# A change to a kernel

A Trainium2 kernel in raw Bass. Each change is traced through the code before it is run; then its result is given, and at the end why.

## The kernel

This version passes the check below.

~~~python
import concourse.bass as bass
from concourse import mybir
from contextlib import ExitStack
FP32 = mybir.dt.float32
FP32R = mybir.dt.float32r
INT32 = mybir.dt.int32
ALU = mybir.AluOpType
ACT = mybir.ActivationFunctionType
P = 128
B = 512
D = 128
F = 27
FP = 32
NCTX = 16
NPAIR = F * (F - 1) // 2
H1, H2 = 512, 256
J1, J2 = H1 // P, H2 // P
NL = F - 1
CH = B // P
NS = 4
NQ = P // NS
GB = 2
GRAM_M = 32 * (NS - 1) + F - 1
GF = 4
N_PICK = 9
PICK_LOW = 5
SPLIT = 15
TABLE_ROWS = 1250
RING = 10
ACT_HOT = 2
KT = 3
LOW = range(1, SPLIT)
HIGH = range(SPLIT, F)
LOW_STEPS = (len(LOW) + 3) // 4
HIGH_ROWS = [SPLIT + KT * g + KT - 1 for g in range(4)]
def high_place(n):
    return divmod(n - SPLIT, KT)
def low_place(n):
    return (n - 1) % 4, (n - 1) // 4
def pack_free_rows():
    free = [[32 - HIGH_ROWS[g], 32 * g + HIGH_ROWS[g], t] for g in range(4) for t in range(KT)]
    slots = {}
    for n in reversed(LOW):
        room = min((f for f in free if f[0] >= n), key=lambda f: f[0])
        slots[n] = (room[1], room[2])
        room[0] -= n
        room[1] += n
    ctx, row = [], 0
    for room in sorted(free, key=lambda f: -f[0]):
        k = min(room[0], NCTX - row)
        if k > 0:
            ctx.append((row, k, room[1], room[2]))
            row += k
    return slots, ctx
LOW_AT, CTX_AT = pack_free_rows()
def plan_features(rows):
    order = sorted(range(F), key=lambda f: (rows[f], f))
    picked, gathered = sorted(order[:N_PICK]), sorted(order[N_PICK:])
    n_low = SPLIT - PICK_LOW
    return picked[:PICK_LOW] + gathered[:n_low] + gathered[n_low:] + picked[PICK_LOW:]
PICK_POS = list(range(PICK_LOW)) + list(range(F - N_PICK + PICK_LOW, F))
GATHER_POS = range(PICK_LOW, F - N_PICK + PICK_LOW)
LOW_GROUPS = [range(a, min(a + GF, SPLIT)) for a in range(PICK_LOW, SPLIT, GF)]
GROUPS = LOW_GROUPS + [range(a, min(a + GF, GATHER_POS[-1] + 1)) for a in range(SPLIT, GATHER_POS[-1] + 1, GF)]
QSTEP = 8
QB = QSTEP // GB
GRAMS = [(c, q0) for c in range(CH) for q0 in range(0, NQ, QSTEP)]
GRAMS_OF_CHUNK = NQ // QSTEP
def turns(chunk, first=0, end=len(GROUPS)):
    return [("turn", chunk, k) for k in range(first, end)]
def grams(chunk, first=0, end=GRAMS_OF_CHUNK):
    return [("gram", chunk * GRAMS_OF_CHUNK + i) for i in range(first, end)]
STEPS = [("pick", i) for i in range(6)] + turns(0) + [("pick", i) for i in range(6, N_PICK)]
STEPS += grams(0) + turns(1) + grams(1) + [("layer1", 0)] + [("layer2", 0), ("layer3", 0)] + turns(2)
STEPS += grams(2) + turns(3, 0, 3) + [("layer1", 1), ("layer2", 1), ("layer3", 1)]
STEPS += turns(3, 3) + grams(3, 0, 2) + [("layer1", 2)] + grams(3, 2) + [("layer2", 2), ("layer3", 2)]
STEPS += [("layer1", 3), ("layer2", 3), ("layer3", 3)]
FILLS = [s for s in STEPS if s[0] in ("pick", "turn")]
def fill_evicted(fill):
    kind = FILLS[fill][0]
    return kind, sum(1 for s in FILLS[:fill + 1] if s[0] == kind)
def turns_evicted(chunk, k):
    return 1 + [s for s in FILLS if s[0] == "turn"].index(("turn", chunk, k))
def build(nc, ids, ids_t, tables, feature, ctx_t, w1, w1_low, b1, w2, b2, w3, out):
    with ExitStack() as stack:
        def sbuf(name, shape, dt=FP32):
            return stack.enter_context(nc.sbuf_tensor(name, shape, dt))
        def psum(name, shape):
            return stack.enter_context(nc.psum_tensor(name, shape, FP32))
        def sem(name):
            return stack.enter_context(nc.semaphore(name))
        picked = [tables[feature[pos]] for pos in PICK_POS]
        blocks = [-(-t.shape[0] // P) for t in picked]
        parts = [t.shape[0] // b for t, b in zip(picked, blocks)]
        assert all(p * b == t.shape[0] for p, b, t in zip(parts, blocks, picked))
        first_block = [sum(blocks[:i]) for i in range(N_PICK + 1)]
        max_blocks = max(blocks)
        spread = P - 16
        idx = sbuf("idx", [P, CH, F], INT32)
        ids_all = sbuf("ids_all", [P, N_PICK, B], INT32)
        row_of = {b: sbuf(f"row_of_{b}", [P, b]) for b in sorted(set(blocks))}
        minus_row = {b: sbuf(f"minus_row_{b}", [P, b]) for b in sorted(set(blocks))}
        table = sbuf("table", [P, 2, max_blocks, D])
        table_hi = sbuf("table_hi", [P, 2, max_blocks, D], FP32R)
        table_lo = sbuf("table_lo", [P, 2, max_blocks, D], FP32R)
        hot = sbuf("hot", [P, RING, B], FP32R)
        distance = sbuf("distance", [P, B])
        ident = sbuf("ident", [P, P])
        rows = sbuf("rows", [P, CH, len(GATHER_POS), D])
        emb = sbuf("emb", [P, CH, NQ, NS, FP])
        z = sbuf("z", [P, KT, B])
        z_low = sbuf("z_low", [P, LOW_STEPS, B])
        w1s = sbuf("w1s", [P, KT, H1])
        w2s = sbuf("w2s", [P, J1, H2])
        w3s = sbuf("w3s", [P, J2])
        b1s = sbuf("b1s", [P, J1])
        b2s = sbuf("b2s", [P, J2])
        h1 = sbuf("h1", [P, 2, J1, P])
        h2 = sbuf("h2", [P, 2, J2, P])
        y = sbuf("y", [1, B])
        turn_bank = [psum(f"turn_bank_{i}", [P, GF, P]) for i in range(2)]
        gram = psum("gram", [P, 2 * GB, 512])
        hidden = [psum(f"hidden_{i}", [P, 4, P]) for i in range(2)]
        low_w1 = table[:, :, :, :].rearrange("p a b d -> p (a b d)")[:, 0:LOW_STEPS * H1]
        ids_in = sem("ids_in")
        first_ids_in = sem("first_ids_in")
        other_ids_in = sem("other_ids_in")
        table_in = [sem(f"table_in_{i}") for i in range(2)]
        gathered = [[sem(f"gathered_{c}_{k}") for k in range(len(GROUPS))] for c in range(CH)]
        rows_numbered = sem("rows_numbered")
        rows_negated = sem("rows_negated")
        ident_zeroed = sem("ident_zeroed")
        ident_made = sem("ident_made")
        emb_zeroed = sem("emb_zeroed")
        z_zeroed = sem("z_zeroed")
        hi_written = sem("hi_written")
        lo_written = sem("lo_written")
        hot_dve = sem("hot_dve")
        hot_act = sem("hot_act")
        distance_written = sem("distance_written")
        hot_used = sem("hot_used")
        weights_in = sem("weights_in")
        turned = sem("turned")
        emb_act = sem("emb_act")
        emb_dve = sem("emb_dve")
        gram_done = sem("gram_done")
        z_dve = sem("z_dve")
        z_act = sem("z_act")
        low_moved = [sem(f"low_moved_{c}") for c in range(CH - 1)]
        low_w1_in = sem("low_w1_in")
        l1_done = sem("l1_done")
        h1_written = sem("h1_written")
        l2_done = sem("l2_done")
        h2_written = sem("h2_written")
        l3_done = sem("l3_done")
        y_written = sem("y_written")
        out_stored = sem("out_stored")
        n_weight_dmas = 5 + len(CTX_AT)
        block = stack.enter_context(nc.Block())
        def act_blocks(i):
            return range(blocks[i] - ACT_HOT, blocks[i])
        def hot_slot(i, k):
            return (first_block[i] + k) % RING
        def gram_quadrants(i):
            return range(0, 3) if i % 2 else range(0, 2)
        def evict_gram(copy, i, quadrants):
            c, q0 = GRAMS[i]
            bank = (i % 2) * GB
            for s in quadrants:
                src = gram[32 * s:32 * s + 32, bank:bank + GB, 0:QB * NS * NL].rearrange(
                    "p k (q s n) -> p k q s n", q=QB, s=NS)[:, :, :, s, :]
                col = c * P + s * NQ + q0
                for g in range(4):
                    steps = len(range(1 + g, SPLIT, 4))
                    dst = z_low[32 * g:32 * g + SPLIT - 1, 0:steps, col:col + QSTEP]
                    copy(dst.rearrange("p t (k q) -> p k q t", k=GB), src[0:SPLIT - 1, :, :, g:g + 4 * steps - 3:4])
                    first = SPLIT + KT * g - 1
                    dst = z[32 * g:32 * g + HIGH_ROWS[g], :, col:col + QSTEP]
                    last = copy(dst.rearrange("p t (k q) -> p k q t", k=GB),
                                src[0:HIGH_ROWS[g], :, :, first:first + KT])
            return last
        @block.sync
        def _(sp):
            def load_table(i):
                if i >= 2:
                    sp.wait_ge(lo_written, i - 1)
                view = picked[i].rearrange("(p b) d -> p b d", b=blocks[i])
                for a, e in ((0, spread), (spread, parts[i])):
                    sp.dma_start(table[a:e, i % 2, 0:blocks[i], :], view[a:e, :, :]).then_inc(table_in[i % 2], 16)
            sp.dma_start(idx[:, :, :], ids.rearrange("(c p) f -> p c f", p=P)).then_inc(ids_in, 16)
            sp.dma_start(ids_all[:, 0, :], ids_t[0:1, 0:B].to_broadcast([P, B])).then_inc(first_ids_in, 16)
            load_table(0)
            sp.dma_start(ids_all[:, 1:N_PICK, :].rearrange("p i b -> p (i b)"),
                         ids_t[0:1, B:N_PICK * B].to_broadcast([P, (N_PICK - 1) * B])).then_inc(other_ids_in, 16)
            for i in range(1, N_PICK):
                load_table(i)
            sp.dma_start(w1s[:, :, :], w1).then_inc(weights_in, 16)
            sp.dma_start(w2s[:, :, :], w2.rearrange("(t p) n -> p t n", p=P)).then_inc(weights_in, 16)
            sp.dma_start(w3s[:, :], w3).then_inc(weights_in, 16)
            sp.dma_start(b1s[:, :], b1).then_inc(weights_in, 16)
            sp.dma_start(b2s[:, :], b2).then_inc(weights_in, 16)
            sp.wait_ge(z_zeroed, 2)
            for row, k, part, t in CTX_AT:
                sp.dma_start(z[part:part + k, t, :], ctx_t[row:row + k, :]).then_inc(weights_in, 16)
            sp.wait_ge(lo_written, N_PICK)
            sp.dma_start(low_w1, w1_low).then_inc(low_w1_in, 16)
            for c in range(CH - 1):
                sp.wait_ge(z_dve, GRAMS_OF_CHUNK * (c + 1))
                sp.wait_ge(z_act, GRAMS_OF_CHUNK * (c + 1))
                cols = slice(c * P, (c + 1) * P)
                for n in LOW:
                    g, t = low_place(n)
                    part, kt = LOW_AT[n]
                    sp.dma_start(z[part:part + n, kt, cols], z_low[32 * g:32 * g + n, t, cols]).then_inc(
                        low_moved[c], 16)
            sp.wait_ge(y_written, CH)
            sp.dma_start(out, y[:, :]).then_inc(out_stored, 16)
            sp.wait_ge(out_stored, 16)
        @block.gpsimd
        def _(pool):
            for b in row_of:
                nc.gpsimd.iota(row_of[b][:, :], pattern=[[1, b]], base=0, channel_multiplier=b,
                               allow_small_or_imprecise_dtypes=True).then_inc(rows_numbered, 1)
            nc.gpsimd.memset(ident[:, :], 0.0).then_inc(ident_zeroed, 1)
            pool.wait_ge(ident_zeroed, 1)
            nc.gpsimd.affine_select(out=ident[:, :], in_=ident[:, :], compare_op=ALU.not_equal, fill=1.0,
                                    base=0, pattern=[[-1, P]], channel_multiplier=1).then_inc(ident_made, 1)
            pool.wait_ge(ids_in, 16)
            for c in range(CH):
                for k, group in enumerate(GROUPS):
                    for pos in group:
                        f = feature[pos]
                        pool.indirect_dma_start(
                            out=rows[:, c, pos - PICK_LOW, :], out_offset=None, in_=tables[f][:, :],
                            in_offset=bass.IndirectOffsetOnAxis(ap=idx[:, c, f:f + 1], axis=0),
                        ).then_inc(gathered[c][k], 16)
        @block.vector
        def _(dve):
            def make_hot(i):
                dve.wait_ge(other_ids_in if i else first_ids_in, 16)
                n = parts[i]
                for k in range(blocks[i]):
                    if k in act_blocks(i):
                        continue
                    if first_block[i] + k >= RING:
                        dve.wait_ge(hot_used, first_block[i] + k - RING + 1)
                    nc.vector.tensor_scalar(hot[0:n, hot_slot(i, k), :], ids_all[0:n, i, :],
                                            row_of[blocks[i]][0:n, k:k + 1], None, ALU.is_equal).then_inc(hot_dve, 1)
            def split_low(i):
                n = parts[i]
                dve.wait_ge(hi_written, i + 1)
                if i >= 2:
                    dve.wait_ge(hot_used, first_block[i - 1])
                nc.vector.tensor_tensor(table_lo[0:n, i % 2, 0:blocks[i], :], table[0:n, i % 2, 0:blocks[i], :],
                                        table_hi[0:n, i % 2, 0:blocks[i], :].bitcast(FP32),
                                        ALU.subtract).then_inc(lo_written, 1)
            dve.wait_ge(rows_numbered, len(row_of))
            for b in row_of:
                nc.vector.tensor_scalar(minus_row[b][:, :], row_of[b][:, :], -1.0, None,
                                        ALU.mult).then_inc(rows_negated, 1)
            make_hot(0)
            split_low(0)
            split_low(1)
            for step in STEPS:
                if step[0] == "pick":
                    i = step[1]
                    if i + 1 < N_PICK:
                        make_hot(i + 1)
                    if i + 2 < N_PICK:
                        split_low(i + 2)
                    if i == N_PICK - 4:
                        nc.vector.memset(z[:, :, :], 0.0).then_inc(z_zeroed, 1)
                        nc.vector.memset(z_low[:, :, (CH - 1) * P:B], 0.0).then_inc(z_zeroed, 1)
                    if i == N_PICK - 2:
                        nc.vector.memset(emb[:, :, :, :, F:FP].rearrange("p c q s f -> p (c q s) f"),
                                         0.0).then_inc(emb_zeroed, 1)
                elif step[0] == "turn":
                    _, c, k = step
                    group = GROUPS[k]
                    fill = FILLS.index(step)
                    dve.wait_ge(turned, turns_evicted(c, k))
                    nc.vector.tensor_copy(
                        emb[:, c, :, :, group[0]:group[-1] + 1],
                        turn_bank[fill % 2][:, 0:len(group), :].rearrange("p f (s q) -> p q s f", s=NS),
                    ).then_inc(emb_dve, 1)
                elif step[0] == "gram":
                    if step[1] == 0:
                        dve.wait_ge(z_zeroed, 2)
                    dve.wait_ge(gram_done, step[1] + 1)
                    evict_gram(nc.vector.tensor_copy, step[1], gram_quadrants(step[1])).then_inc(z_dve, 1)
        @block.scalar
        def _(act):
            def split_high(i):
                n = parts[i]
                act.wait_ge(table_in[i % 2], 32 * (i // 2 + 1))
                if i >= 2:
                    act.wait_ge(hot_used, first_block[i - 1])
                nc.scalar.copy(table_hi[0:n, i % 2, 0:blocks[i], :], table[0:n, i % 2, 0:blocks[i], :]).then_inc(
                    hi_written, 1)
            def make_hot(i):
                n = parts[i]
                act.wait_ge(other_ids_in if i else first_ids_in, 16)
                for k in act_blocks(i):
                    made = ACT_HOT * i + k - act_blocks(i)[0]
                    if first_block[i] + k >= RING:
                        act.wait_ge(hot_used, first_block[i] + k - RING + 1)
                    if made >= 1:
                        act.wait_ge(hot_act, made)
                    nc.scalar.activation(distance[0:n, :], ids_all[0:n, i, :], ACT.Abs,
                                         bias=minus_row[blocks[i]][0:n, k:k + 1]).then_inc(distance_written, 1)
                    act.wait_ge(distance_written, made + 1)
                    nc.scalar.activation(hot[0:n, hot_slot(i, k), :], distance[0:n, :], ACT.Relu,
                                         bias=1.0, scale=-1.0).then_inc(hot_act, 1)
            act.wait_ge(rows_negated, len(row_of))
            split_high(0)
            make_hot(0)
            split_high(1)
            for step in STEPS:
                if step[0] == "pick":
                    i = step[1]
                    fill = FILLS.index(step)
                    if i + 1 < N_PICK:
                        make_hot(i + 1)
                    act.wait_ge(hot_used, first_block[i + 1])
                    nc.scalar.copy(
                        emb[:, :, :, :, PICK_POS[i]],
                        turn_bank[fill % 2][:, :, :].rearrange("p c (s q) -> p c q s", s=NS)).then_inc(emb_act, 1)
                    if i + 2 < N_PICK:
                        split_high(i + 2)
                elif step[0] == "gram":
                    if step[1] == 0:
                        act.wait_ge(z_zeroed, 2)
                    act.wait_ge(gram_done, step[1] + 1)
                    evict_gram(nc.scalar.copy, step[1], range(gram_quadrants(step[1])[-1] + 1, NS)).then_inc(z_act, 1)
                elif step[0] == "layer1":
                    c = step[1]
                    if c == 0:
                        act.wait_ge(weights_in, 16 * n_weight_dmas)
                    for j in range(J1):
                        if j % 2 == 0:
                            act.wait_ge(l1_done, 2 * c + j // 2 + 1)
                        last = nc.scalar.activation(h1[:, c % 2, j, :], hidden[j // 2][:, j % 2, :], ACT.Relu,
                                                    bias=b1s[:, j:j + 1])
                    last.then_inc(h1_written, 1)
                elif step[0] == "layer2":
                    c = step[1]
                    for j in range(J2):
                        act.wait_ge(l2_done, 2 * c + j + 1)
                        last = nc.scalar.activation(h2[:, c % 2, j, :], hidden[j][:, 2, :], ACT.Relu,
                                                    bias=b2s[:, j:j + 1])
                    last.then_inc(h2_written, 1)
                elif step[0] == "layer3":
                    c = step[1]
                    act.wait_ge(l3_done, c + 1)
                    nc.scalar.copy(y[:, c * P:(c + 1) * P], hidden[0][0:1, 3, :]).then_inc(y_written, 1)
        @block.tensor
        def _(pe):
            def wait_bank(fill):
                if fill >= 2:
                    kind, count = fill_evicted(fill - 2)
                    if kind == "pick":
                        pe.wait_ge(emb_act, count)
                    else:
                        pe.wait_ge(emb_dve, count)
            pe.wait_ge(ident_made, 1)
            for step in STEPS:
                if step[0] == "pick":
                    i = step[1]
                    fill = FILLS.index(step)
                    wait_bank(fill)
                    pe.wait_ge(lo_written, i + 1)
                    n = parts[i]
                    bank = turn_bank[fill % 2][:, :, :].rearrange("p c s -> p (c s)")
                    dve_blocks = blocks[i] - ACT_HOT
                    for k in range(blocks[i]):
                        if k in act_blocks(i):
                            pe.wait_ge(hot_act, ACT_HOT * i + k - dve_blocks + 1)
                        else:
                            pe.wait_ge(hot_dve, first_block[i] - ACT_HOT * i + k + 1)
                        nc.tensor.matmul(bank, table_hi[0:n, i % 2, k, :], hot[0:n, hot_slot(i, k), :],
                                         start=(k == 0), stop=False)
                        last = nc.tensor.matmul(bank, table_lo[0:n, i % 2, k, :], hot[0:n, hot_slot(i, k), :],
                                                start=False, stop=(k == blocks[i] - 1))
                        last.then_inc(hot_used, 1)
                elif step[0] == "turn":
                    _, c, k = step
                    group = GROUPS[k]
                    fill = FILLS.index(step)
                    wait_bank(fill)
                    pe.wait_ge(gathered[c][k], 16 * len(group))
                    for pos in group:
                        last = nc.tensor.transpose(turn_bank[fill % 2][:, pos - group[0], :],
                                                   rows[:, c, pos - PICK_LOW, :], ident[:, :])
                    last.then_inc(turned, 1)
                elif step[0] == "gram":
                    i = step[1]
                    c, q0 = GRAMS[i]
                    if i == 0:
                        pe.wait_ge(emb_zeroed, 1)
                        pe.wait_ge(emb_act, N_PICK)
                    if i >= 2:
                        pe.wait_ge(z_dve, i - 1)
                        pe.wait_ge(z_act, i - 1)
                    pe.wait_ge(emb_dve, turns_evicted(c, len(GROUPS) - 1))
                    for k in range(GB):
                        for qq in range(QB):
                            q = q0 + k * QB + qq
                            last = nc.tensor.matmul(
                                gram[0:GRAM_M, (i % 2) * GB + k, qq * NS * NL:(qq + 1) * NS * NL],
                                emb[:, c, q, :, :].rearrange("p s f -> p (s f)")[:, 0:GRAM_M],
                                emb[:, c, q, :, 1:F], start=True, stop=True)
                    last.then_inc(gram_done, 1)
                elif step[0] == "layer1":
                    c = step[1]
                    cols = slice(c * P, (c + 1) * P)
                    if c == 0:
                        pe.wait_ge(weights_in, 16 * n_weight_dmas)
                    else:
                        pe.wait_ge(y_written, c)
                    pe.wait_ge(z_dve, GRAMS_OF_CHUNK * (c + 1))
                    pe.wait_ge(z_act, GRAMS_OF_CHUNK * (c + 1))
                    terms = [(w1s[:, t, :], z[:, t, cols]) for t in range(KT)]
                    if c < CH - 1:
                        pe.wait_ge(low_moved[c], 16 * len(LOW))
                    else:
                        pe.wait_ge(low_w1_in, 16)
                        terms += [(low_w1[:, t * H1:(t + 1) * H1], z_low[:, t, cols]) for t in range(LOW_STEPS)]
                    for j in range(J1):
                        for t, (w, x) in enumerate(terms):
                            last = nc.tensor.matmul(hidden[j // 2][:, j % 2, :], w[:, j * P:(j + 1) * P], x,
                                                    start=(t == 0), stop=(t == len(terms) - 1))
                        if j % 2 == 1:
                            last.then_inc(l1_done, 1)
                elif step[0] == "layer2":
                    c = step[1]
                    pe.wait_ge(h1_written, c + 1)
                    for j in range(J2):
                        for t in range(J1):
                            last = nc.tensor.matmul(hidden[j][:, 2, :], w2s[:, t, j * P:(j + 1) * P],
                                                    h1[:, c % 2, t, :], start=(t == 0), stop=(t == J1 - 1))
                        last.then_inc(l2_done, 1)
                elif step[0] == "layer3":
                    c = step[1]
                    pe.wait_ge(h2_written, c + 1)
                    for t in range(J2):
                        last = nc.tensor.matmul(hidden[0][0:1, 3, :], w3s[:, t:t + 1],
                                                h2[:, c % 2, t, :], start=(t == 0), stop=(t == J2 - 1))
                    last.then_inc(l3_done, 1)
def kernel(**inputs):
    import numpy as _np
    import concourse.bacc as _bacc
    from concourse import mybir as _mybir
    from concourse.bass_utils import run_bass_kernel_spmd as _run
    nc = _bacc.Bacc("TRN2", target_bir_lowering=False, num_devices=1)
    arrays = {}
    def dram(name, a):
        a = _np.ascontiguousarray(a)
        arrays[f"in_{name}_dram"] = a
        return nc.dram_tensor(f"in_{name}_dram", a.shape, _mybir.dt.from_np(a.dtype), kind="ExternalInput").ap()
    ids = dram("ids", inputs["ids"])
    tables = [dram(f"tbl_{f}", inputs[f"tbl_{f}"]) for f in range(F)]
    feature = plan_features([t.shape[0] for t in tables])
    ids_t = dram("ids_t", _np.asarray(inputs["ids"]).T[[feature[pos] for pos in PICK_POS]].reshape(1, N_PICK * B))
    ctx_t = dram("ctx_t", _np.asarray(inputs["dense_ctx"]).T)
    w_top1 = _np.asarray(inputs["W_top1"])
    w1_rows = _np.zeros((P, KT, H1), w_top1.dtype)
    first_pair = [f * (F - 1) - f * (f - 1) // 2 - f - 1 for f in range(F)]
    w1_low_rows = _np.zeros((P, LOW_STEPS, H1), w_top1.dtype)
    for n in range(1, F):
        part, t = LOW_AT[n] if n < SPLIT else (32 * high_place(n)[0], high_place(n)[1])
        for m in range(n):
            a, b = sorted((feature[m], feature[n]))
            w1_rows[part + m, t] = w_top1[first_pair[a] + b]
            if n < SPLIT:
                g, t_low = low_place(n)
                w1_low_rows[32 * g + m, t_low] = w_top1[first_pair[a] + b]
    w1_low = dram("W_top1_low", w1_low_rows.reshape(P, LOW_STEPS * H1))
    for row, k, part, t in CTX_AT:
        w1_rows[part:part + k, t] = w_top1[NPAIR + row:NPAIR + row + k]
    w1 = dram("W_top1", w1_rows)
    b1 = dram("b_top1", _np.asarray(inputs["b_top1"]).reshape(J1, P).T)
    w2 = dram("W_top2", inputs["W_top2"])
    b2 = dram("b_top2", _np.asarray(inputs["b_top2"]).reshape(J2, P).T)
    w3 = dram("W_top3", _np.asarray(inputs["W_top3"]).reshape(J2, P).T)
    out = nc.dram_tensor("out_0_dram", (1, B), FP32, kind="ExternalOutput").ap()
    build(nc, ids, ids_t, tables, feature, ctx_t, w1, w1_low, b1, w2, b2, w3, out)
    r = _run(nc, [arrays], core_ids=[0])
    return _np.asarray(r.results[0]["out_0_dram"]).reshape(B, 1)
~~~

## The check

Each version is built for the chip and then run in the instruction-level simulator with its race detector on. The run must end, and the outputs must be finite and agree with the reference within bounds. A version can fail by a data race, a semaphore race, a deadlock, NaN or inf, wrong values, a read of memory that it has not written, or a refusal by the build. The simulator fills memory that was never written with NaN and refuses most reads of bytes that still belong to an earlier tile.

## Change 1, to the kernel above

~~~diff
--- before.py
+++ after.py
@@ -26,7 +26,10 @@
 PICK_LOW = 5
 SPLIT = 15
 TABLE_ROWS = 1250
+IDS_PARTS = [(0, 1), (1, 3), (3, N_PICK)]
 RING = 10
+SPLITS = 3
+ROW_CHUNKS = 3
 ACT_HOT = 2
 KT = 3
 LOW = range(1, SPLIT)
@@ -64,23 +67,32 @@
 GROUPS = LOW_GROUPS + [range(a, min(a + GF, GATHER_POS[-1] + 1)) for a in range(SPLIT, GATHER_POS[-1] + 1, GF)]
 QSTEP = 8
 QB = QSTEP // GB
+MOVED = CH - 2
 GRAMS = [(c, q0) for c in range(CH) for q0 in range(0, NQ, QSTEP)]
 GRAMS_OF_CHUNK = NQ // QSTEP
 def turns(chunk, first=0, end=len(GROUPS)):
     return [("turn", chunk, k) for k in range(first, end)]
 def grams(chunk, first=0, end=GRAMS_OF_CHUNK):
     return [("gram", chunk * GRAMS_OF_CHUNK + i) for i in range(first, end)]
-STEPS = [("pick", i) for i in range(6)] + turns(0) + [("pick", i) for i in range(6, N_PICK)]
-STEPS += grams(0) + turns(1) + grams(1) + [("layer1", 0)] + [("layer2", 0), ("layer3", 0)] + turns(2)
-STEPS += grams(2) + turns(3, 0, 3) + [("layer1", 1), ("layer2", 1), ("layer3", 1)]
-STEPS += turns(3, 3) + grams(3, 0, 2) + [("layer1", 2)] + grams(3, 2) + [("layer2", 2), ("layer3", 2)]
-STEPS += [("layer1", 3), ("layer2", 3), ("layer3", 3)]
+def weave(*runs):
+    return [step for run in runs for step in run]
+def picks(first, end):
+    return [("pick", i) for i in range(first, end)]
+STEPS = weave(
+    picks(0, 4), turns(0, 0, 1), picks(4, 5), turns(0, 1, 3), picks(5, 6), turns(0, 3, 4), picks(6, 7), turns(0, 4),
+    picks(7, N_PICK),
+    grams(0, 0, 2), turns(1, 0, 1), grams(0, 2, 3), turns(1, 1, 3), grams(0, 3, 4), turns(1, 3),
+    grams(1), [("layer1", 0)], turns(2, 0, 2), [("layer2", 0)], turns(2, 2, 3), [("layer3", 0)], turns(2, 3),
+    grams(2, 0, 2), [("layer1", 1)], grams(2, 2, 3), [("layer2", 1)], grams(2, 3), [("layer3", 1)], turns(3, 0, 2),
+    [("layer1", 2)], turns(3, 2, 3), [("layer2", 2)], turns(3, 3, 4), [("layer3", 2)], turns(3, 4),
+    grams(3), [("layer1", 3), ("layer2", 3), ("layer3", 3)])
 FILLS = [s for s in STEPS if s[0] in ("pick", "turn")]
-def fill_evicted(fill):
-    kind = FILLS[fill][0]
-    return kind, sum(1 for s in FILLS[:fill + 1] if s[0] == kind)
-def turns_evicted(chunk, k):
-    return 1 + [s for s in FILLS if s[0] == "turn"].index(("turn", chunk, k))
+def on_act(step):
+    return step[0] == "pick" or step[2] % 2 == 1
+def evicted(step):
+    return sum(1 for s in FILLS[:FILLS.index(step) + 1] if on_act(s) == on_act(step))
+def turned_at(step):
+    return sum(1 for s in FILLS[:FILLS.index(step) + 1] if s[0] == "turn")
 def build(nc, ids, ids_t, tables, feature, ctx_t, w1, w1_low, b1, w2, b2, w3, out):
     with ExitStack() as stack:
         def sbuf(name, shape, dt=FP32):
@@ -101,12 +113,12 @@
         row_of = {b: sbuf(f"row_of_{b}", [P, b]) for b in sorted(set(blocks))}
         minus_row = {b: sbuf(f"minus_row_{b}", [P, b]) for b in sorted(set(blocks))}
         table = sbuf("table", [P, 2, max_blocks, D])
-        table_hi = sbuf("table_hi", [P, 2, max_blocks, D], FP32R)
-        table_lo = sbuf("table_lo", [P, 2, max_blocks, D], FP32R)
+        table_hi = sbuf("table_hi", [P, SPLITS, max_blocks, D], FP32R)
+        table_lo = sbuf("table_lo", [P, SPLITS, max_blocks, D], FP32R)
         hot = sbuf("hot", [P, RING, B], FP32R)
-        distance = sbuf("distance", [P, B])
+        distance = sbuf("distance", [P, ACT_HOT, B])
         ident = sbuf("ident", [P, P])
-        rows = sbuf("rows", [P, CH, len(GATHER_POS), D])
+        rows = sbuf("rows", [P, ROW_CHUNKS, len(GATHER_POS), D])
         emb = sbuf("emb", [P, CH, NQ, NS, FP])
         z = sbuf("z", [P, KT, B])
         z_low = sbuf("z_low", [P, LOW_STEPS, B])
@@ -123,8 +135,7 @@
         hidden = [psum(f"hidden_{i}", [P, 4, P]) for i in range(2)]
         low_w1 = table[:, :, :, :].rearrange("p a b d -> p (a b d)")[:, 0:LOW_STEPS * H1]
         ids_in = sem("ids_in")
-        first_ids_in = sem("first_ids_in")
-        other_ids_in = sem("other_ids_in")
+        ids_all_in = [sem(f"ids_all_in_{part}") for part in range(len(IDS_PARTS))]
         table_in = [sem(f"table_in_{i}") for i in range(2)]
         gathered = [[sem(f"gathered_{c}_{k}") for k in range(len(GROUPS))] for c in range(CH)]
         rows_numbered = sem("rows_numbered")
@@ -146,7 +157,7 @@
         gram_done = sem("gram_done")
         z_dve = sem("z_dve")
         z_act = sem("z_act")
-        low_moved = [sem(f"low_moved_{c}") for c in range(CH - 1)]
+        low_moved = [sem(f"low_moved_{c}") for c in range(MOVED)]
         low_w1_in = sem("low_w1_in")
         l1_done = sem("l1_done")
         h1_written = sem("h1_written")
@@ -157,12 +168,20 @@
         out_stored = sem("out_stored")
         n_weight_dmas = 5 + len(CTX_AT)
         block = stack.enter_context(nc.Block())
+        def ids_part(i):
+            return next(k for k, (a, e) in enumerate(IDS_PARTS) if a <= i < e)
         def act_blocks(i):
             return range(blocks[i] - ACT_HOT, blocks[i])
         def hot_slot(i, k):
             return (first_block[i] + k) % RING
+        def evict_turn(engine, copy, step):
+            _, c, k = step
+            group = GROUPS[k]
+            engine.wait_ge(turned, turned_at(step))
+            return copy(emb[:, c, :, :, group[0]:group[-1] + 1],
+                        turn_bank[FILLS.index(step) % 2][:, 0:len(group), :].rearrange("p f (s q) -> p q s f", s=NS))
         def gram_quadrants(i):
-            return range(0, 3) if i % 2 else range(0, 2)
+            return range(0, 2)
         def evict_gram(copy, i, quadrants):
             c, q0 = GRAMS[i]
             bank = (i % 2) * GB
@@ -187,12 +206,17 @@
                 view = picked[i].rearrange("(p b) d -> p b d", b=blocks[i])
                 for a, e in ((0, spread), (spread, parts[i])):
                     sp.dma_start(table[a:e, i % 2, 0:blocks[i], :], view[a:e, :, :]).then_inc(table_in[i % 2], 16)
+            def load_ids(part):
+                a, e = IDS_PARTS[part]
+                sp.dma_start(ids_all[:, a:e, :].rearrange("p i b -> p (i b)"),
+                             ids_t[0:1, a * B:e * B].to_broadcast([P, (e - a) * B])).then_inc(ids_all_in[part], 16)
             sp.dma_start(idx[:, :, :], ids.rearrange("(c p) f -> p c f", p=P)).then_inc(ids_in, 16)
-            sp.dma_start(ids_all[:, 0, :], ids_t[0:1, 0:B].to_broadcast([P, B])).then_inc(first_ids_in, 16)
+            load_ids(0)
             load_table(0)
-            sp.dma_start(ids_all[:, 1:N_PICK, :].rearrange("p i b -> p (i b)"),
-                         ids_t[0:1, B:N_PICK * B].to_broadcast([P, (N_PICK - 1) * B])).then_inc(other_ids_in, 16)
-            for i in range(1, N_PICK):
+            load_ids(1)
+            load_table(1)
+            load_ids(2)
+            for i in range(2, N_PICK):
                 load_table(i)
             sp.dma_start(w1s[:, :, :], w1).then_inc(weights_in, 16)
             sp.dma_start(w2s[:, :, :], w2.rearrange("(t p) n -> p t n", p=P)).then_inc(weights_in, 16)
@@ -204,7 +228,7 @@
                 sp.dma_start(z[part:part + k, t, :], ctx_t[row:row + k, :]).then_inc(weights_in, 16)
             sp.wait_ge(lo_written, N_PICK)
             sp.dma_start(low_w1, w1_low).then_inc(low_w1_in, 16)
-            for c in range(CH - 1):
+            for c in range(MOVED):
                 sp.wait_ge(z_dve, GRAMS_OF_CHUNK * (c + 1))
                 sp.wait_ge(z_act, GRAMS_OF_CHUNK * (c + 1))
                 cols = slice(c * P, (c + 1) * P)
@@ -225,19 +249,23 @@
             pool.wait_ge(ident_zeroed, 1)
             nc.gpsimd.affine_select(out=ident[:, :], in_=ident[:, :], compare_op=ALU.not_equal, fill=1.0,
                                     base=0, pattern=[[-1, P]], channel_multiplier=1).then_inc(ident_made, 1)
+            nc.gpsimd.memset(z[:, :, :], 0.0).then_inc(z_zeroed, 1)
+            nc.gpsimd.memset(z_low[:, :, MOVED * P:B], 0.0).then_inc(z_zeroed, 1)
             pool.wait_ge(ids_in, 16)
             for c in range(CH):
                 for k, group in enumerate(GROUPS):
+                    if c >= ROW_CHUNKS:
+                        pool.wait_ge(turned, turned_at(("turn", c - ROW_CHUNKS, k)))
                     for pos in group:
                         f = feature[pos]
                         pool.indirect_dma_start(
-                            out=rows[:, c, pos - PICK_LOW, :], out_offset=None, in_=tables[f][:, :],
+                            out=rows[:, c % ROW_CHUNKS, pos - PICK_LOW, :], out_offset=None, in_=tables[f][:, :],
                             in_offset=bass.IndirectOffsetOnAxis(ap=idx[:, c, f:f + 1], axis=0),
                         ).then_inc(gathered[c][k], 16)
         @block.vector
         def _(dve):
             def make_hot(i):
-                dve.wait_ge(other_ids_in if i else first_ids_in, 16)
+                dve.wait_ge(ids_all_in[ids_part(i)], 16)
                 n = parts[i]
                 for k in range(blocks[i]):
                     if k in act_blocks(i):
@@ -249,15 +277,13 @@
             def split_low(i):
                 n = parts[i]
                 dve.wait_ge(hi_written, i + 1)
-                if i >= 2:
-                    dve.wait_ge(hot_used, first_block[i - 1])
-                nc.vector.tensor_tensor(table_lo[0:n, i % 2, 0:blocks[i], :], table[0:n, i % 2, 0:blocks[i], :],
-                                        table_hi[0:n, i % 2, 0:blocks[i], :].bitcast(FP32),
+                if i >= SPLITS:
+                    dve.wait_ge(hot_used, first_block[i - SPLITS + 1])
+                nc.vector.tensor_tensor(table_lo[0:n, i % SPLITS, 0:blocks[i], :], table[0:n, i % 2, 0:blocks[i], :],
+                                        table_hi[0:n, i % SPLITS, 0:blocks[i], :].bitcast(FP32),
                                         ALU.subtract).then_inc(lo_written, 1)
+            nc.vector.memset(emb[:, :, :, :, F:FP].rearrange("p c q s f -> p (c q s) f"), 0.0).then_inc(emb_zeroed, 1)
             dve.wait_ge(rows_numbered, len(row_of))
-            for b in row_of:
-                nc.vector.tensor_scalar(minus_row[b][:, :], row_of[b][:, :], -1.0, None,
-                                        ALU.mult).then_inc(rows_negated, 1)
             make_hot(0)
             split_low(0)
             split_low(1)
@@ -268,21 +294,8 @@
                         make_hot(i + 1)
                     if i + 2 < N_PICK:
                         split_low(i + 2)
-                    if i == N_PICK - 4:
-                        nc.vector.memset(z[:, :, :], 0.0).then_inc(z_zeroed, 1)
-                        nc.vector.memset(z_low[:, :, (CH - 1) * P:B], 0.0).then_inc(z_zeroed, 1)
-                    if i == N_PICK - 2:
-                        nc.vector.memset(emb[:, :, :, :, F:FP].rearrange("p c q s f -> p (c q s) f"),
-                                         0.0).then_inc(emb_zeroed, 1)
-                elif step[0] == "turn":
-                    _, c, k = step
-                    group = GROUPS[k]
-                    fill = FILLS.index(step)
-                    dve.wait_ge(turned, turns_evicted(c, k))
-                    nc.vector.tensor_copy(
-                        emb[:, c, :, :, group[0]:group[-1] + 1],
-                        turn_bank[fill % 2][:, 0:len(group), :].rearrange("p f (s q) -> p q s f", s=NS),
-                    ).then_inc(emb_dve, 1)
+                elif step[0] == "turn" and not on_act(step):
+                    evict_turn(dve, nc.vector.tensor_copy, step).then_inc(emb_dve, 1)
                 elif step[0] == "gram":
                     if step[1] == 0:
                         dve.wait_ge(z_zeroed, 2)
@@ -293,26 +306,29 @@
             def split_high(i):
                 n = parts[i]
                 act.wait_ge(table_in[i % 2], 32 * (i // 2 + 1))
-                if i >= 2:
-                    act.wait_ge(hot_used, first_block[i - 1])
-                nc.scalar.copy(table_hi[0:n, i % 2, 0:blocks[i], :], table[0:n, i % 2, 0:blocks[i], :]).then_inc(
+                if i >= SPLITS:
+                    act.wait_ge(hot_used, first_block[i - SPLITS + 1])
+                nc.scalar.copy(table_hi[0:n, i % SPLITS, 0:blocks[i], :], table[0:n, i % 2, 0:blocks[i], :]).then_inc(
                     hi_written, 1)
             def make_hot(i):
                 n = parts[i]
-                act.wait_ge(other_ids_in if i else first_ids_in, 16)
-                for k in act_blocks(i):
-                    made = ACT_HOT * i + k - act_blocks(i)[0]
+                act.wait_ge(ids_all_in[ids_part(i)], 16)
+                for d, k in enumerate(act_blocks(i)):
+                    if i >= 1:
+                        act.wait_ge(hot_act, ACT_HOT * (i - 1) + d + 1)
+                    nc.scalar.activation(distance[0:n, d, :], ids_all[0:n, i, :], ACT.Abs,
+                                         bias=minus_row[blocks[i]][0:n, k:k + 1]).then_inc(distance_written, 1)
+                for d, k in enumerate(act_blocks(i)):
                     if first_block[i] + k >= RING:
                         act.wait_ge(hot_used, first_block[i] + k - RING + 1)
-                    if made >= 1:
-                        act.wait_ge(hot_act, made)
-                    nc.scalar.activation(distance[0:n, :], ids_all[0:n, i, :], ACT.Abs,
-                                         bias=minus_row[blocks[i]][0:n, k:k + 1]).then_inc(distance_written, 1)
-                    act.wait_ge(distance_written, made + 1)
-                    nc.scalar.activation(hot[0:n, hot_slot(i, k), :], distance[0:n, :], ACT.Relu,
+                    act.wait_ge(distance_written, ACT_HOT * i + d + 1)
+                    nc.scalar.activation(hot[0:n, hot_slot(i, k), :], distance[0:n, d, :], ACT.Relu,
                                          bias=1.0, scale=-1.0).then_inc(hot_act, 1)
+            act.wait_ge(rows_numbered, len(row_of))
+            for b in row_of:
+                nc.scalar.mul(minus_row[b][:, :], row_of[b][:, :], -1.0).then_inc(rows_negated, 1)
+            split_high(0)
             act.wait_ge(rows_negated, len(row_of))
-            split_high(0)
             make_hot(0)
             split_high(1)
             for step in STEPS:
@@ -327,6 +343,8 @@
                         turn_bank[fill % 2][:, :, :].rearrange("p c (s q) -> p c q s", s=NS)).then_inc(emb_act, 1)
                     if i + 2 < N_PICK:
                         split_high(i + 2)
+                elif step[0] == "turn" and on_act(step):
+                    evict_turn(act, nc.scalar.copy, step).then_inc(emb_act, 1)
                 elif step[0] == "gram":
                     if step[1] == 0:
                         act.wait_ge(z_zeroed, 2)
@@ -357,11 +375,8 @@
         def _(pe):
             def wait_bank(fill):
                 if fill >= 2:
-                    kind, count = fill_evicted(fill - 2)
-                    if kind == "pick":
-                        pe.wait_ge(emb_act, count)
-                    else:
-                        pe.wait_ge(emb_dve, count)
+                    before = FILLS[fill - 2]
+                    pe.wait_ge(emb_act if on_act(before) else emb_dve, evicted(before))
             pe.wait_ge(ident_made, 1)
             for step in STEPS:
                 if step[0] == "pick":
@@ -377,9 +392,9 @@
                             pe.wait_ge(hot_act, ACT_HOT * i + k - dve_blocks + 1)
                         else:
                             pe.wait_ge(hot_dve, first_block[i] - ACT_HOT * i + k + 1)
-                        nc.tensor.matmul(bank, table_hi[0:n, i % 2, k, :], hot[0:n, hot_slot(i, k), :],
+                        nc.tensor.matmul(bank, table_hi[0:n, i % SPLITS, k, :], hot[0:n, hot_slot(i, k), :],
                                          start=(k == 0), stop=False)
-                        last = nc.tensor.matmul(bank, table_lo[0:n, i % 2, k, :], hot[0:n, hot_slot(i, k), :],
+                        last = nc.tensor.matmul(bank, table_lo[0:n, i % SPLITS, k, :], hot[0:n, hot_slot(i, k), :],
                                                 start=False, stop=(k == blocks[i] - 1))
                         last.then_inc(hot_used, 1)
                 elif step[0] == "turn":
@@ -390,18 +405,20 @@
                     pe.wait_ge(gathered[c][k], 16 * len(group))
                     for pos in group:
                         last = nc.tensor.transpose(turn_bank[fill % 2][:, pos - group[0], :],
-                                                   rows[:, c, pos - PICK_LOW, :], ident[:, :])
+                                                   rows[:, c % ROW_CHUNKS, pos - PICK_LOW, :], ident[:, :])
                     last.then_inc(turned, 1)
                 elif step[0] == "gram":
                     i = step[1]
                     c, q0 = GRAMS[i]
                     if i == 0:
                         pe.wait_ge(emb_zeroed, 1)
-                        pe.wait_ge(emb_act, N_PICK)
                     if i >= 2:
                         pe.wait_ge(z_dve, i - 1)
                         pe.wait_ge(z_act, i - 1)
-                    pe.wait_ge(emb_dve, turns_evicted(c, len(GROUPS) - 1))
+                    if q0 == 0:
+                        own = [s for s in FILLS if s[0] == "pick" or s[1] == c]
+                        pe.wait_ge(emb_act, max(evicted(s) for s in own if on_act(s)))
+                        pe.wait_ge(emb_dve, max(evicted(s) for s in own if not on_act(s)))
                     for k in range(GB):
                         for qq in range(QB):
                             q = q0 + k * QB + qq
@@ -420,7 +437,7 @@
                     pe.wait_ge(z_dve, GRAMS_OF_CHUNK * (c + 1))
                     pe.wait_ge(z_act, GRAMS_OF_CHUNK * (c + 1))
                     terms = [(w1s[:, t, :], z[:, t, cols]) for t in range(KT)]
-                    if c < CH - 1:
+                    if c < MOVED:
                         pe.wait_ge(low_moved[c], 16 * len(LOW))
                     else:
                         pe.wait_ge(low_w1_in, 16)
~~~

### Trace

1. Hunks in order.
- Constants: `IDS_PARTS`, `SPLITS = 3`, `ROW_CHUNKS = 3`, `MOVED = CH - 2` = 2.
- `STEPS` is interleaved anew; `on_act`, `evicted` and `turned_at` replace the old counters.
- `table_hi` and `table_lo` have three slots, `distance` two, `rows` three chunks.
- Semaphores: three `ids_all_in`, two `low_moved`.
- `evict_turn` is shared; `gram_quadrants` is always `range(0, 2)`.
- SP: ids arrive in three parts; only chunks 0 and 1 are moved.
- Pool: it clears `z` and `z_low[:, :, 256:512]`; gathers of chunk 3 reuse row slot 0 after a `turned` wait.
- DVE: `emb` is cleared first, there is no negation, slots go by `% SPLITS`, and only even turns are evicted.
- ACT: negation, two-slot `distance`, odd turns.
- PE: `wait_bank`, split slots, row slots, `emb` waits at `q0 == 0`, and layer 1 with low weights for c = 2 and 3.

2. Ids. `ids_part` gives 0 for i=0, 1 for i=1,2 and 2 for 3..8. The source slices are 0:B, B:3B and 3B:9B, matching `ids_all[:, a:e, :]`. Each semaphore has one DMA and is waited at 16, the full count that the Trainium skill's DMA page requires. Both `make_hot` functions wait for the right part.

3. Tables. `table` keeps two slots. `load_table(i)` waits `lo_written >= i-1`, so split i-2 has read its slot. That split had waited for `hi_written`, so the ACT read is done as well. Each `table_in` wait takes 32 per load, and the next load on that semaphore is behind this chain.

4. Split slots. For i=3, slot 0 was used by i=0; the wait is `hot_used >= first_block[1]`, every block of pick 0. For i=8 it is `first_block[6]`, the end of pick 5, whose slot is 2 = 8 % 3. Could ACT overwrite `table_hi` while DVE still subtracts i-3? PE took `lo_written, i - 2` before pick i-3's matmuls, so `hot_used` orders the DVE read too. PE reads with the same `i % SPLITS`.

5. Negation and distance. ACT waits for all `rows_numbered`, writes `minus_row`, then waits `rows_negated` at its full count before the first Abs. `split_high(0)` between them uses neither buffer.
For i=0, Abs d=0,1 raise `distance_written` to 1 and 2; the Relus wait 1 and 2. For i=1, Abs waits `hot_act` 1 and 2, the Relus of i=0 on the same slots, and the Relus wait 3 and 4. For i=8 the Abs waits are 15, 16 and the Relu waits 17, 18. The Trainium skill states that ScalarE's queue is strict FIFO, and one engine makes all these increments. The ring waits remain before each hot write.

6. Pool clears. `z_zeroed` reaches 2 from two Pool memsets. All waits (SP before context, DVE and ACT before gram 0) ask for the whole 2. Is any eviction or context row possible before zeroing? `sp.wait_ge(z_zeroed, 2)` and the two `step[1] == 0` waits close that. The memsets touch SBUF only.
`emb` columns 27:32 are cleared by DVE; evictions write 0..26, and PE still waits `emb_zeroed`.

7. Row reuse. Gather positions are 5..22. Groups are 5–8, 9–12, 13–14, 15–18, 19–22, hence k=0..4. Chunk 3, group k waits `turned >= turned_at(("turn", 0, k))`, 1..5 in turn. The increment sits on the group's last transpose and PE matmuls complete in order, so the old rows have been read. PE had also waited for their gathers. Chunk 3 has its own `gathered[3][k]`, so PE cannot take old rows. Chunk 0's turns need no chunk 3 gather, so no cycle forms.

8. Turn-bank counts. FILLS start p0,p1,p2,p3,t00,p4,t01,t02,p5,t03,p6,t04,p7,p8. ACT counts p0..p3=1..4, p4=5, t01=6, p5=7, t03=8, p6=9, p7=10, p8=11; DVE counts t00=1, t02=2, t04=3.
Fill 4 waits `emb_act` 3 (fill 2); fill 6, t01, waits `emb_dve` 1 (fill 4); fill 8, p5, waits `emb_act` 6 (fill 6). Each names the earlier user of its bank. `evict_turn` waits the matching `turned` count and reads `FILLS.index(step) % 2`. The last fill, t34, waits for t32 on DVE. Both copies have a partition dimension and three free dimensions; ACT may read PSUM and write SBUF.

9. Gram inputs. At gram 0 PE waits `emb_act` 11 and `emb_dve` 3, covering all nine picks and chunk 0. Every later chunk waits at `q0 == 0`, after all its turns in STEPS; later grams follow on PE. Dropping `emb_act, N_PICK` loses nothing. `emb` is never reused across chunks.

10. Gram eviction. DVE takes quadrants 0,1 and ACT 2,3 of the same banks. The Trainium skill's PSUM page reports accesses in different quadrants as clean. The union is complete. The highest partition read is 96+26-1 = 121, below `GRAM_M` = 122. Gram i waits both engines' counts i-1, so gram i-2 is drained.

11. Low rows. For c=0,1, SP moves 14 pieces and PE waits 16*14. For c=2,3 PE waits `low_w1_in` and uses 3+4 terms over 128 partitions. Are unwritten `z_low` bytes included? Groups 2 and 3 evict only three steps and each group only 14 rows, but columns 256:512 were all cleared. Are low pairs counted twice? At chunks 2 and 3 the `LOW_AT` rows of `z` remain zero, so only `low_w1` contributes. The weights overwrite `table` after `lo_written, N_PICK`.

12. Progress. At pick i both `make_hot(i+1)` calls may need blocks of pick i. PE obtains those from `make_hot(i)` and `split_low(i)`, made at earlier steps, and the bank from fill-2. `split_low(i+2)` needs `split_high(i+2)`, which needs a table load released by `split_low(i)`. SP moves chunk 0 after four grams, while PE reaches layer1 0 after eight; layer1 1 follows ten grams. `y_written, c` comes from an earlier layer3. Layers 1 to 3 of one chunk keep their hidden-bank handshakes with turns or grams between them, which use other banks.

13. Space. `TABLE_ROWS` 1250 points to 10 blocks of 125, although input shapes are not printed. On that basis: table 10240, splits 30720, hot 20480, rows 27648, emb 65536, ids_all 18432, z and z_low 14336, w1s 6144, w2s 4096, distance 4096, ident 512, h1 4096, h2 2048, y 2048, idx 432, small items about 112. The total is 210976 bytes. The roughly 208 KiB usable is 212992, leaving about 2 KB. Growth is 10240 + 2048 - 9216 = 3072. An eleventh block would add 4096 and overflow, so this rests on the table size. PSUM stays at 8 banks.

14. No ordering or value fault follows from steps 2 to 12. The riskiest new access is chunk 3's gather into row slot 0, closed by `pool.wait_ge(turned, turned_at(("turn", c - ROW_CHUNKS, k)))`. The remaining risk is the narrow SBUF margin. The forecast is a pass.

Verdict before the run: it passes the check (chance of passing: 88 in 100).

### Result

The version passed the check.

## Why change 1 passed

A near version deadlocked:

~~~text
DeadlockException: Deadlock detected!
simulate(): machine quiescent with 23 timeline(s) still parked — deadlock:
  core 0 I-1299: parked on SemWait { wait: SyncWait { sync_type: semaphore, id: 135, ant_name: Some("hot_act"), wait_mode: sem_ge_imm, wait_value: Some(1), wait_reg: None }, receive_overhead_ns: 29 }
  core 0 I-303: parked on SemWait { wait: SyncWait { sync_type: semaphore, id: 139, ant_name: Some("turned"), wait_mode: sem_ge_imm, wait_value: Some(1), wait_reg: None }, receive_overhead_ns: 8 }
[cut]
~~~

From that version to this one:

~~~diff
--- before.py
+++ after.py
@@ -325,4 +325,7 @@
                     nc.scalar.activation(hot[0:n, hot_slot(i, k), :], distance[0:n, d, :], ACT.Relu,
                                          bias=1.0, scale=-1.0).then_inc(hot_act, 1)
+            act.wait_ge(rows_numbered, len(row_of))
+            for b in row_of:
+                nc.scalar.mul(minus_row[b][:, :], row_of[b][:, :], -1.0).then_inc(rows_negated, 1)
             split_high(0)
             act.wait_ge(rows_negated, len(row_of))
~~~

The moved negation is the easy place to break. The change deletes the DVE loop that incremented `rows_negated`, while ACT still executes `act.wait_ge(rows_negated, len(row_of))` before `make_hot(0)`. The line that keeps it right is ACT's own `nc.scalar.mul(minus_row[b][:, :], row_of[b][:, :], -1.0).then_inc(rows_negated, 1)`, once per `row_of` entry, behind `rows_numbered`. It also writes the bias that the Abs activations read.

The near version lacks exactly that wait and loop, so nothing increments `rows_negated` and ACT stops there. The code then explains the message. `split_high(0)` stands before the wait, so `lo_written` reaches 1 and PE starts pick 0, then needs `hot_act` at 1: likely I-1299. DVE stops in `split_low(1)` on `hi_written`, short of any turn. The `turned` wait at 1, I-303, is therefore likely Pool's guard on chunk 3's first gather, `turned_at(("turn", 0, 0))`. Both are consequences; the printed part of the message does not show the `rows_negated` wait itself.

The deciding rule comes from the code: a wait needs increments that sum to its value. In the kernel before the change, the DVE loop supplied them.

On a chip. No chip run of this version is shown, and a pass in the simulator leaves that open.

The trace in hindsight. Step 5 decided it: it has ACT write all of `minus_row` and meet the full `rows_negated` count before the first Abs. Step 12 says "with turns or grams between them" of the layers of any chunk; that holds for chunks 0 to 2 and is false for chunk 3, which runs `("layer1", 3), ("layer2", 3), ("layer3", 3)` with nothing between. The `h1_written` and `h2_written` waits still order it. The other counts hold on recount, including 11 and 3 at gram 0 and the 210976-byte sum. Step 13 rests on table shapes not printed; the pass settles that the kernel fits for the tested tables. Step 14 names the row-slot reuse as riskiest, while the near version broke at the negation.

To carry over. When a change moves a producer loop from one engine to another, check that the new engine's stream holds the instruction and its increments before the wait kept on that semaphore, and sum them against the wait's value.
